# A change to a kernel

A Trainium2 kernel in raw Bass. Each change is traced through the code before it is run; then its result is given, and at the end why.

## The inputs

From the reference program:

~~~python
kernel_name = 'mk_early_fusion_d2_tok_img1024_r4_2afa81'
~~~

The reference program's inputs, by name, type and shape:

~~~text
x: float32 [8, 256, 256, 1]
txt: float32 [8, 32, 256]
L0_tok_Wa: float32 [1024, 1]
L0_tok_ba: float32 [1]
L0_tok_Wd1: float32 [3072, 3]
L0_tok_bd1: float32 [3]
L0_tok_Wd2: float32 [12288, 3]
L0_tok_bd2: float32 [3]
L0_tok_Wd3: float32 [49152, 3]
L0_tok_bd3: float32 [3]
L0_attn_Wq: float32 [256, 256]
L0_attn_bq: float32 [256]
L0_attn_Wk: float32 [256, 256]
L0_attn_bk: float32 [256]
L0_attn_Wv: float32 [256, 256]
L0_attn_bv: float32 [256]
L0_ffn_router_weight: float32 [8, 256]
L0_ffn_correction_bias: float32 [8]
L0_ffn_w_gate: float32 [8, 256, 128]
L0_ffn_w_up: float32 [8, 256, 128]
L0_ffn_w_down: float32 [8, 128, 256]
L0_ffn_sw_gate: float32 [256, 128]
L0_ffn_sw_up: float32 [256, 128]
L0_ffn_sw_down: float32 [128, 256]
L1_attn_Wq: float32 [256, 256]
L1_attn_bq: float32 [256]
L1_attn_Wk: float32 [64, 256]
L1_attn_bk: float32 [64]
L1_attn_Wv: float32 [64, 256]
L1_attn_bv: float32 [64]
L1_attn_Wo: float32 [256, 256]
L1_attn_bo: float32 [256]
L1_ffn_gate_w: float32 [8, 256]
L1_ffn_lb_bias: float32 [8]
L1_ffn_expert_gate_w: float32 [8, 128, 256]
L1_ffn_expert_up_w: float32 [8, 128, 256]
L1_ffn_expert_down_w: float32 [8, 256, 128]
L1_ffn_shared_gate_w: float32 [256, 256]
L1_ffn_shared_up_w: float32 [256, 256]
L1_ffn_shared_down_w: float32 [256, 256]
~~~

## The kernel

This version passes the check below. Parts that the changes do not touch are left out, as marked.

~~~python
from contextlib import ExitStack
import concourse.bass as bass
from concourse import mybir
ALU = mybir.AluOpType
ACT = mybir.ActivationFunctionType
AX_X = mybir.AxisListType.X
F32 = mybir.dt.float32
F32R = mybir.dt.float32r
ds = bass.ds
P = 128
IMGS = 8
RG = P // IMGS
SIDE = 256
D = 256
KC = D // P
ROWS = SIDE // RG
TXT_T = 2
NT = ROWS + TXT_T
TOK = NT * P
POS = TOK // IMGS
GT = 3
NG = NT // GT
GW = GT * P
REST = NT - GT
NE = 8
LN_EPS = 1e-5
BIG = 3.0e38
NGQ, HPG, HD = 4, 4, 16
HQ = HPG * POS
KT = 96
NKT = POS // KT
CW = 384
NCH = NGQ * NKT * (HQ // CW)
NU = NCH // 2
RING = 12
NS = NGQ * HQ // P
MROW = 96
NAV = NGQ * NKT
WCOLS = {0: (9 * KC * P, 9 * KC * P, 9 * D), 1: (10 * KC * P, 10 * KC * P, 10 * D)}
def wait(eng, sem, value):
    if isinstance(value, int) and value <= 0:
        return
    eng.wait_ge(sem, value)
class Own:
    def __init__(self, eng, sem):
        self.eng, self.sem, self.n, self.base = eng, sem, 0, 0
    def __call__(self, ins):
        ins.then_inc(self.sem, 1)
        self.n += 1
    def settle(self):
        self.eng.wait_ge(self.sem, self.base + self.n)
    def loop(self, lo, hi, per, body):
        start = self.base + self.n
        with self.eng.Fori(lo, hi) as i:
            self.base, self.n = start + (i - lo) * per, 0
            body(i)
            assert self.n == per, (self.n, per)
        self.base, self.n = start + (hi - lo) * per, 0
def build(nc, A, out):
# ... lines 60 to 63 left out
    def at(name, shape, dt, off):
        size = 4
        for n in shape[1:]:
            size *= n
        assert off % 32 == 0 and off + size <= end, (name, off, size, end)
        return nc.alloc_sbuf_tensor_at(name, shape, dt, offset=off)
    def keep(name, shape, dt=F32):
        size = 4
        for n in shape[1:]:
            size *= n
        t = at(name, shape, dt, top[0])
        top[0] += (size + 31) // 32 * 32
        return t
    h = keep("h", [P, NT, D])
    xTh = keep("xTh", [P, KC, TOK], F32R)
    xTl = keep("xTl", [P, KC, TOK], F32R)
    ident = keep("ident", [P, P])
    same_img = keep("same_img", [P, P])
    far_mask = keep("far_mask", [P, P])
# ... lines 83 to 102 left out
    def seq(name, shape, dt=F32, cur=o):
        size = 4
        for n in shape[1:]:
            size *= n
        t = at(name, shape, dt, cur[0])
        cur[0] += (size + 31) // 32 * 32
        return t
    NLV = 3
# ... lines 111 to 134 left out
    FW = 3 * 10 * D * 4
# ... lines 136 to 148 left out
    PT = seq("PT", [P, GT, P], cur=wk)
# ... lines 150 to 160 left out
    def w_part(t, L, part):
        ne = 9 + L
        a = sum(WCOLS[L][:part])
        v = t[:, a:a + WCOLS[L][part]]
        return v.rearrange("p (e k i) -> p e k i", e=ne, k=KC) if part < 2 else v.rearrange("p (e d) -> p e d", e=ne)
# ... lines 166 to 172 left out
    t3 = seq("t3", [P, NT, NE], cur=fk)
    tot = seq("tot", [P, 2 * NE], cur=fk)
    hk = [fk[0]]
    sg = seq("sg", [P, 2, GW], cur=hk)
    aa = seq("aa", [P, 2, GW], cur=hk)
    ah = seq("ah", [P, 2, GW], F32R, cur=hk)
    al = seq("al", [P, 2, GW], F32R, cur=hk)
    k1 = [R1]
    QS = [seq(f"QS{p}", [P, NGQ * HQ], F32R, cur=k1) for p in range(2)]
    KS = [seq(f"KS{p}", [P, NGQ * POS], F32R, cur=k1) for p in range(2)]
    PR = seq("PR", [P, RING, CW], cur=k1)
    VA = [seq(f"VA{p}", [P, NKT, NGQ, 32], cur=k1) for p in range(2)]
    qf = [seq(f"qf{p}", [P, 3, POS], cur=k1) for p in range(2)]
    qh = seq("qh", [P, 3, POS], F32R, cur=k1)
    ql = seq("ql", [P, 3, POS], F32R, cur=k1)
    MX = seq("MX", [P, P], cur=k1)
    Mh = seq("Mh", [NS, P], F32R, cur=k1)
    Ml = seq("Ml", [NS, P], F32R, cur=k1)
    xn1 = at("xn1", [P, 2, GT, D], F32, k1[0])
    yr = [seq(f"yr{p}", [P, NGQ, POS], cur=k1) for p in range(2)]
    SW = NGQ * HPG * POS // P
    sm = seq("sm", [P, SW], cur=k1)
    rec = seq("rec", [P, SW], cur=k1)
    neg1 = at("neg1", [2, NGQ * POS], F32, k1[0])
    assert k1[0] >= R1 + 3 * FW
    yT = seq("yT", [P, NGQ // 2, TOK], cur=k1)
    ak = [max(k1[0], o[0], wk[0], hk[0])]
    recb = at("recb", [P, NGQ, POS], F32, ak[0])
    a1raw = seq("a1raw", [P, KC, 3 * P], cur=ak)
    lgT = seq("lgT", [NE, 2, GW], cur=ak)
    assert ak[0] - 4 * NGQ * POS >= max(k1[0], o[0], wk[0], hk[0])
    xnp = at("xnp", [P, 2, GT, D], F32, ak[0])
    a1h = seq("a1h", [P, KC, 3 * P], F32R, cur=ak)
# ... lines 206 to 208 left out
    PS = ctx.enter_context(nc.psum_tensor("PS", [P, 8, 512], F32))
    scrH = nc.dram_tensor("scrH", (IMGS, P, 3, POS), F32, kind="Internal").ap()
    scrL = nc.dram_tensor("scrL", (IMGS, P, 3, POS), F32, kind="Internal").ap()
    scrS = nc.dram_tensor("scrS", (IMGS, HPG, NGQ, POS), F32, kind="Internal").ap()
    scrR = nc.dram_tensor("scrR", (IMGS, HPG, NGQ, POS), F32, kind="Internal").ap()
    scrM = nc.dram_tensor("scrM", (IMGS, 2, NS, P), F32, kind="Internal").ap()
    S = {}
    def sem(name):
        if name not in S:
            S[name] = ctx.enter_context(nc.semaphore(name))
        return S[name]
    names = """d_x d_txt d_const d_wd d_wd0 d_wd1 d_wd2 d_bias d_qkv d_small d_w0 d_w1 d_a1 d_wo d_out
        dve_own act_own pool_own var_ready std_ready rstd_ready
        pool_hi dots_ready dots_sum wex_in wex_ready wts_ready dsc_ready img_done
        const_pool qkv_hi qkv_split rw_split0 rw_split1
        b_xn b_T b_hi b_x b_qk b_dqk b_aqk b_qs b_hb b_v b_vev b_d2 b_dm b_exp b_pt b_ptev b_av b_res
        w_hi0 w_split0 w_hi1 w_split1
        e_const e_a1h e_a1 e_bo
        e_pr e_prev e_split e_out e_in0 e_in1 e_vt e_va e_s e_mx e_mT e_msplit e_mout e_min
        e_st e_exp e_avt e_yr e_so e_sums e_ro e_rb e_rec e_y e_yt e_sb e_yl e_hi3
        g_wo g_res""".split()
    for n in names:
        sem(n)
    for c in "cep":
        for n in ("xn", "T", "hi", "lo"):
            sem(f"{c}_{n}")
    for L in range(2):
        for n in ("lg", "lgT", "lgt", "st", "sig", "lraw", "tot", "sum", "cmb", "gu", "silu", "mul", "ah", "al", "dn", "acc"):
            sem(f"f{L}_{n}")
    assert len(S) < 200, len(S)
    s = S
    block = ctx.enter_context(nc.Block())
    def group_ps(bank):
        return PS[:, bank:bank + 2, :].rearrange("p b (t c) -> p (b t) c", t=2)[:, 0:GT, :]
    def img(t, i):
        return t.rearrange("p (j c) -> p j c", j=NT)[:, :, ds(i * RG, RG)]
    @block.sync
    def _(sp):
        for n in range(2):
            sp.dma_start(x_in[:, n * 8:n * 8 + 8, :], A["x"][:, n * 8:n * 8 + 8, :]).then_inc(s["d_x"], 16)
        sp.dma_start(h[:, ROWS:NT, :], A["txt"]).then_inc(s["d_txt"], 16)
        for n, t in enumerate((ident, same_img, far_mask)):
            sp.dma_start(t[:, :], A["consts"][:, n, :]).then_inc(s["d_const"], 16)
        sp.dma_start(spread[:, :, :], A["spread"]).then_inc(s["d_const"], 16)
# ... lines 253 to 267 left out
        def minus_ones(p):
            sp.dma_start(KS[p][MROW:MROW + 2, :].bitcast(F32), neg1[:, :]).then_inc(s["d_wo"], 16)
        def stack_out(i):
            sp.wait_ge(s["e_split"], 3 * (i + 1))
            sp.dma_start(scrH[ds(i, 1)].rearrange("o p m q -> (o p) m q"), qh[:, :, :].bitcast(F32)).then_inc(s["e_out"], 16)
            sp.dma_start(scrL[ds(i, 1)].rearrange("o p m q -> (o p) m q"), ql[:, :, :].bitcast(F32)).then_inc(s["e_out"], 16)
        def stack_in(i, p, m):
            if m == 0:
                sp.wait_ge(s["e_out"], 32 * (i + 1))
            if not (isinstance(i, int) and i < 2):
                sp.wait_ge(s["e_st"], (i - 2) * NU + NU // 2 * (m + 1))
            for n, src in enumerate((scrH, scrH, scrL)):
                sp.dma_start(QS[p][n * HD:n * HD + HD, m * 8 * POS:(m + 1) * 8 * POS].bitcast(F32).rearrange("d (h q) -> d h q", h=8),
                             src[ds(i, 1), :, m, :].rearrange("o (h d) q -> d (o h) q", d=HD)).then_inc(s[f"e_in{m}"], 16)
            for n, src in enumerate((scrH, scrL, scrH)):
                sp.dma_start(KS[p][n * HD:n * HD + HD, m * 2 * POS:(m + 1) * 2 * POS].bitcast(F32).rearrange("d (g q) -> d g q", g=2),
                             src[ds(i, 1), m * 2 * HD:(m + 1) * 2 * HD, 2, :].rearrange("o (g d) q -> d (o g) q", d=HD)).then_inc(s[f"e_in{m}"], 16)
        def max_rows(i, p):
            sp.wait_ge(s["e_msplit"], i + 1)
            for n, src in enumerate((Mh, Ml)):
                sp.dma_start(scrM[ds(i, 1), n].rearrange("o c r -> (o c) r"), src[:, :].bitcast(F32)).then_inc(s["e_mout"], 16)
            sp.wait_ge(s["e_mout"], 32 * (i + 1))
            sp.dma_start(QS[p][MROW:MROW + 2, :].bitcast(F32), scrM[ds(i, 1)].rearrange("o n c r -> (o n) (c r)")).then_inc(s["e_min"], 16)
        def turn(it, p, pr, sp_, st):
            if pr:
                stack_out(it)
                stack_in(it, p, 0)
            if sp_:
                max_rows(it - 1, 1 - p)
            if pr:
                stack_in(it, p, 1)
        sp.wait_ge(s["e_const"], 3)
        turn(0, 0, True, False, False)
        sp.wait_ge(s["e_const"], 4)
        minus_ones(0)
        minus_ones(1)
        turn(1, 1, True, True, False)
        turn(2, 0, True, True, True)
        turn(3, 1, True, True, True)
        with sp.Fori(2, 4) as r:
            turn(2 * r, 0, True, True, True)
            turn(2 * r + 1, 1, True, True, True)
        turn(8, 0, False, True, True)
        sp.wait_ge(s["e_st"], NU * IMGS)
        sp.wait_ge(s["e_rb"], 16 * 2 * HPG * (IMGS - 1))
        sp.dma_start(W_raw[1][:, :], A["w1"]).then_inc(s["d_w1"], 16)
        with sp.Fori(0, NG) as g:
            sp.wait_ge(s["f1_acc"], 10 * (g + 1))
            sp.dma_start(out[:, ds(g * GT, GT), :], h[:, ds(g * GT, GT), :]).then_inc(s["d_out"], 16)
        sp.wait_ge(s["d_out"], 16 * NG)
    @block.gpsimd
    def _(pool):
        own = Own(pool, s["pool_own"])
        nc.gpsimd.memset(ones[:, :], 1.0).then_inc(s["const_pool"], 1)
        nc.gpsimd.memset(minus_half[:, :], -0.5).then_inc(s["const_pool"], 1)
        nc.gpsimd.memset(cmb[:, :, :], 1.0).then_inc(s["const_pool"], 1)
        def root(g):
            z = slice(g * GT, g * GT + GT)
            pool.wait_ge(s["var_ready"], 6 + g + 1)
            nc.gpsimd.tensor_tensor(rstd[:, z], mt[:, 0, z], minus_half[:, 0:1].broadcast_to([P, GT]), ALU.pow).then_inc(s["rstd_ready"], 1)
        pool.wait_ge(s["const_pool"], 3)
        pool.wait_ge(s["d_x"], 32)
        xv = x_in[:, :, :].rearrange("p r (c t) -> p r c t", t=2)
        own(nc.gpsimd.tensor_tensor(hi[0][:, :, :], xv[:, :, :, 0], xv[:, :, :, 1], ALU.subtract))
        own.settle()
        hv = hi[0][:, :, :].rearrange("p (r t) c -> p r t c", t=2)
        nc.gpsimd.tensor_tensor(det[0][:, 1], hv[:, :, 0, :], hv[:, :, 1, :], ALU.add)
        nc.gpsimd.tensor_tensor(det[0][:, 2], hv[:, :, 0, :], hv[:, :, 1, :], ALU.subtract).then_inc(s["pool_hi"], 1)
        pool.wait_ge(s["qkv_hi"], 1)
        nc.gpsimd.tensor_tensor(qkv_l[:, :, :, :], qkv_raw[:, :, :, :], qkv_h[:, :, :, :].bitcast(F32), ALU.subtract).then_inc(s["qkv_split"], 1)
        pool.wait_ge(s["d_small"], 16 * 8)
        pool.wait_ge(s["qkv_hi"], 2)
        for L in range(2):
            nc.gpsimd.tensor_tensor(rwl[L][:, :, :], rw[L][:, :, :], rwh[L][:, :, :].bitcast(F32), ALU.subtract).then_inc(s["rw_split0"], 1)
        n0 = sum(WCOLS[0]) // NG
        def l0(i):
            pool.wait_ge(s["b_aqk"], 2 * i + 1)
            wait(pool, s["b_d2"], i)
            nc.gpsimd.tensor_tensor(qs[:, :], qsq[:, 0], qsq[:, 1], ALU.add)
            pool.wait_ge(s["b_aqk"], 2 * i + 2)
            nc.gpsimd.tensor_tensor(ks[:, :], ksq[:, 0], ksq[:, 1], ALU.add).then_inc(s["b_qs"], 1)
            pool.wait_ge(s["b_xn"], i + 1)
            for t in range(GT):
                nc.gpsimd.tensor_tensor(h[:, ds(i * GT + t, 1), :].squeeze(1), h[:, ds(i * GT + t, 1), :].squeeze(1), bv0[:, :], ALU.add).then_inc(s["b_hb"], 1)
            pool.wait_ge(s["w_hi0"], i + 1)
            nc.gpsimd.tensor_tensor(W_l[0][:, ds(i * n0, n0)], W_raw[0][:, ds(i * n0, n0)], W_h[0][:, ds(i * n0, n0)].bitcast(F32), ALU.subtract).then_inc(s["w_split0"], 1)
        l0(0)
        with pool.Fori(1, NG) as i:
            l0(i)
        pool.wait_ge(s["e_a1h"], 1)
        nc.gpsimd.tensor_tensor(a1l[:, :, :], a1raw[:, :, :], a1h[:, :, :].bitcast(F32), ALU.subtract).then_inc(s["e_a1"], 1)
        pool.wait_ge(s["f0_acc"], NG * 9)
        nc.gpsimd.memset(neg1[:, :], -1.0).then_inc(s["e_const"], 1)
        nc.gpsimd.memset(MX[:, :], 0.0).then_inc(s["e_const"], 1)
        def zeros(p):
            own(nc.gpsimd.memset(QS[p][:, :].bitcast(F32), 0.0))
            own(nc.gpsimd.memset(KS[p][:, :].bitcast(F32), 0.0))
            own.settle()
            pool.sem_inc(s["e_const"], 1)
        zeros(0)
        zeros(1)
        def low_halves(it, p):
            for m in range(3):
                pool.wait_ge(s["e_hi3"], 3 * it + m + 1)
                if m == 0:
                    wait(pool, s["e_out"], 32 * it)
                nc.gpsimd.tensor_tensor(ql[:, m], qf[p][:, m], qh[:, m].bitcast(F32), ALU.subtract).then_inc(s["e_split"], 1)
        low_halves(0, 0)
        for p in range(2):
            own(nc.gpsimd.memset(VA[p][:, :, :, :], 0.0))
        own.settle()
        for p in range(2):
            own(nc.gpsimd.memset(VA[p][0:KT, :, 0::2, HD:HD + 1], 1.0))
            own(nc.gpsimd.memset(VA[p][0:KT, :, 1::2, 0:1], 1.0))
        own(nc.gpsimd.memset(recb[:, :, :], 0.0))
        own.settle()
        pool.sem_inc(s["e_const"], 1)
        own(nc.gpsimd.memset(PR[96:P, :, :], 0.0))
        own.settle()
        pool.sem_inc(s["e_const"], 1)
        low_halves(1, 1)
        pool.wait_ge(s["e_xn"], NG)
        with pool.Fori(0, NT) as j:
            nc.gpsimd.tensor_tensor(h[:, ds(j, 1), :].squeeze(1), h[:, ds(j, 1), :].squeeze(1), bo1[:, :], ALU.add).then_inc(s["e_bo"], 1)
        def divide(it, p):
            i = it - 3
            pool.wait_ge(s["e_rb"], 16 * 2 * HPG * (i + 1))
            nc.gpsimd.tensor_tensor(recb[:, :, :], yr[1 - p][:, :, :], recb[:, :, :], ALU.mult).then_inc(s["e_y"], 1)
            pool.wait_ge(s["e_y"], i + 1)
            for q in range(NGQ // 2):
                nc.gpsimd.tensor_tensor(img(yT[:, q, :], i), recb[:, 2 * q, :].rearrange("p (j c) -> p j c", j=NT),
                                        recb[:, 2 * q + 1, :].rearrange("p (j c) -> p j c", j=NT), ALU.add).then_inc(s["e_yt"], 1)
        low_halves(2, 0)
# ... lines 401 to 407 left out
        for it in range(8, 10):
# ... lines 409 to 412 left out
        for g in range(NG):
# ... lines 414 to 416 left out
            pool.wait_ge(s["w_hi1"], g + 1)
            nc.gpsimd.tensor_tensor(W_l[1][:, z], W_raw[1][:, z], W_h[1][:, z].bitcast(F32), ALU.subtract).then_inc(s["w_split1"], 1)
    @block.scalar
    def _(act):
        A_ = nc.scalar.activation
# ... lines 422 to 442 left out
        def std(a, n):
            roots[0] += 1
            act.wait_ge(s["var_ready"], roots[0])
            A_(rstd[:, a:a + n], mt[:, 0, a:a + n], ACT.Sqrt).then_inc(s["std_ready"], 1)
        std(0, GT)
        n0 = sum(WCOLS[0]) // NG
        def ln_hi(i):
            act.wait_ge(s["b_T"], i + 1)
            wait(act, s["b_v"], i)
            A_(xwh[:, :, :].rearrange("p k (t c) -> p t k c", t=GT), group_ps(2).rearrange("p t (k c) -> p t k c", k=KC), ACT.Copy).then_inc(s["b_hi"], 1)
        def l0(i, prev, cur, nxt):
# ... lines 454 to 469 left out
            if cur:
                if isinstance(i, int) and i == 0:
                    act.wait_ge(s["d_w0"], 16)
                A_(W_h[0][:, ds(i * n0, n0)], W_raw[0][:, ds(i * n0, n0)], ACT.Copy).then_inc(s["w_hi0"], 1)
                act.wait_ge(s["b_dm"], i + 1)
                wait(act, s["b_pt"], i)
# ... lines 476 to 487 left out
        def high(c, g, bank):
            act.wait_ge(s[f"{c}_T"], g + 1)
            A_(xTh[:, :, ds(g * GW, GW)].rearrange("p k (t c) -> p t k c", t=GT), group_ps(bank).rearrange("p t (k c) -> p t k c", k=KC), ACT.Copy).then_inc(s[f"{c}_hi"], 1)
        def logits(L, g, b, bank):
            act.wait_ge(s[f"f{L}_lg"], g + 1)
            A_(lgT[:, b], PS[0:NE, bank, 0:GW], ACT.Copy).then_inc(s[f"f{L}_lgT"], 1)
        def prep(c, off, L=None):
            for g in range(NG):
                high(c, g, g % 2 * 2 + off)
                if g == 1:
                    std(REST, GT)
                if L is not None and g:
                    logits(L, g - 1, (g - 1) % 2, 6)
            if L is not None:
                logits(L, NG - 1, 1, 6)
        def sigmoid(L, bank):
            if L == 0:
                act.wait_ge(s["f0_lgt"], NG)
                A_(sc[:, :, :], PS[:, bank, 0:NT * NE].rearrange("p (j e) -> p j e", e=NE), ACT.Sigmoid).then_inc(s["f0_sig"], 1)
            else:
                act.wait_ge(s["f1_lraw"], 1)
                A_(sc[:, :, :], sc[:, :, :], ACT.Sigmoid).then_inc(s["f1_sig"], 1)
        def experts(L, gu):
            ne = 9 + L
            def body(r):
                for k in range(gu * ne):
                    n = r * (gu * ne) + k
                    b = k % 2
                    act.wait_ge(s[f"f{L}_gu"], n + 1)
                    A_(sg[:, b], PS[:, b, 0:GW], ACT.Silu).then_inc(s[f"f{L}_silu"], 1)
                    act.wait_ge(s[f"f{L}_mul"], n + 1)
                    wait(act, s[f"f{L}_dn"], n - 1)
                    A_(ah[:, b], aa[:, b], ACT.Copy).then_inc(s[f"f{L}_ah"], 1)
# ... lines 521 to 530 left out
        prep("e", 0)
        def turn(it, p):
            for U in range(NU):
                if live(it, 2):
                    i = it - 2
                    if U == 0 and isinstance(it, int) and it == 2:
                        act.wait_ge(s["e_const"], 6)
                    act.wait_ge(s["e_st"], i * NU + U + 1)
                    old = (2 * U + 1 - RING) // 3
                    wait(act, s["e_avt"], i * NAV + old + 1)
                    c0 = (2 * U) % RING
                    b = 2 * (U % 2)
                    A_(PR[0:KT, c0:c0 + 2, :], PS[0:KT, b:b + 2, 0:CW], ACT.Exp).then_inc(s["e_exp"], 1)
                if U in PR_U and live(it, 0):
                    m = PR_U.index(U)
                    act.wait_ge(s["e_prev"], 3 * it + m + 1)
                    if m == 0:
                        wait(act, s["e_out"], 32 * it)
                    A_(qh[:, m], qf[p][:, m], ACT.Copy).then_inc(s["e_hi3"], 1)
                if U == VT_U and live(it, 1):
                    if isinstance(it, int) and it == 1:
                        act.wait_ge(s["e_const"], 5)
                    act.wait_ge(s["e_vt"], it)
                    wait(act, s["e_avt"], (it - 2) * NAV)
                    for kt in range(NKT):
                        ins = A_(VA[1 - p][0:KT, kt, :, :].rearrange("p (a x) (b d) -> p a (x b) d", x=2, b=2)[:, :, 0:4:3, :],
                                 PS[0:KT, 7, kt * P + 64:kt * P + P].rearrange("p (a b d) -> p a b d", a=2, b=2), ACT.Copy)
                    ins.then_inc(s["e_va"], 1)
                for k, g in y_at(U):
                    if live(it, k):
                        y_raw(it - k, g, p ^ (k % 2), k)
                if live(it, 3) and not last_image(it - 3):
                    i = it - 3
                    if U in SUM_U:
                        b = SUM_U.index(U)
                        act.wait_ge(s["e_yr"], NGQ * (i + 1))
                        r = 0 if b else HD
                        act.dma_start(scrS[ds(i, 1), :, b::2].rearrange("o h g q -> (o h) g q"), yr[1 - p][r:P:32, b::2, :]).then_inc(s["e_so"], 16)
                    if U == SM_U:
                        act.wait_ge(s["e_so"], 32 * (i + 1))
                        wait(act, s["e_rec"], i)
                        act.dma_start(sm[:, :], scrS[ds(i, 1)].rearrange("o h g q -> (o h g q)").rearrange("(p c) -> p c", c=SW)).then_inc(s["e_sums"], 16)
                    if U == RO_U:
                        act.wait_ge(s["e_rec"], i + 1)
                        act.dma_start(scrR[ds(i, 1)].rearrange("o h g q -> (o h g q)").rearrange("(p c) -> p c", c=SW), rec[:, :]).then_inc(s["e_ro"], 16)
                    if U in RB_U:
                        hh, b = divmod(RB_U.index(U), 2)
                        if U == RB_U[0]:
                            act.wait_ge(s["e_ro"], 16 * (i + 1))
                            wait(act, s["e_yt"], NGQ // 2 * i)
                        r = 32 * hh + HD * b
                        act.dma_start(recb[r:r + HD, b::2, :], scrR[ds(i, 1), hh, b::2].broadcast_to([HD, NGQ // 2, POS])).then_inc(s["e_rb"], 16)
        def y_raw(i, g, p, k):
            act.wait_ge(s["e_avt"], NAV * i + NKT * (g + 1))
            if k == 2:
                wait(act, s["e_y"], i - 1)
            A_(yr[p][:, g], PS[:, 6, 0:POS], ACT.Copy).then_inc(s["e_yr"], 1)
        for it in range(4):
            turn(it, it % 2)
# ... lines 590 to 592 left out
        for it in range(8, 11):
# ... lines 594 to 609 left out
    def _(dve):
        V = nc.vector
        own = Own(dve, s["dve_own"])
# ... lines 613 to 626 left out
        def invert(a, n):
            roots[0] += 1
            dve.wait_ge(s["std_ready"], roots[0])
            own(V.reciprocal(rstd[:, a:a + n], rstd[:, a:a + n]))
            own.settle()
        dve.wait_ge(s["d_x"], 32)
        src = x_in[:, :, :]
# ... lines 634 to 668 left out
        own.settle()
        V.tensor_tensor(e3, l3, wmx[:, :].unsqueeze(2).broadcast_to([P, 3, 3]), ALU.subtract).then_inc(s["wex_in"], 1)
        dve.wait_ge(s["wex_ready"], 1)
        own(V.tensor_reduce(wsm[:, 0:3], e3, AX_X, ALU.add))
# ... lines 673 to 700 left out
        def bn(j, tile):
            return V.bn_stats(stats[:, ds(j, 1), :].squeeze(1), tile)
# ... lines 703 to 706 left out
        def normalise(dst, j):
            return V.tensor_scalar(dst, h[:, ds(j, 1), :].squeeze(1), mv[:, ds(j, 1), 0:1].squeeze(1),
                                   rstd[:, ds(j, 1)], ALU.subtract, ALU.mult)
        def xn_group(i):
            wait(dve, s["b_T"], i)
            for t in range(GT):
                ins = normalise(xn[:, t], i * GT + t)
            ins.then_inc(s["b_xn"], 1)
        def ln_lo(i):
            dve.wait_ge(s["b_hi"], i + 1)
            V.tensor_tensor(xwl[:, :, :].rearrange("p k (t c) -> p t k c", t=GT), group_ps(2).rearrange("p t (k c) -> p t k c", k=KC),
                            xwh[:, :, :].rearrange("p k (t c) -> p t k c", t=GT).bitcast(F32), ALU.subtract).then_inc(s["b_x"], 1)
        def l0(i, prev, cur, nxt):
            if nxt:
# ... lines 721 to 776 left out
        def xn_(c, g, buf):
            for t in range(GT):
                ins = normalise(buf[:, t], g * GT + t)
            ins.then_inc(s[f"{c}_xn"], 1)
        def low(c, g, bank):
            dve.wait_ge(s[f"{c}_hi"], g + 1)
            V.tensor_tensor(xTl[:, :, ds(g * GW, GW)].rearrange("p k (t c) -> p t k c", t=GT), group_ps(bank).rearrange("p t (k c) -> p t k c", k=KC),
                            xTh[:, :, ds(g * GW, GW)].rearrange("p k (t c) -> p t k c", t=GT).bitcast(F32), ALU.subtract).then_inc(s[f"{c}_lo"], 1)
        def prep(c, buf, off):
            for g in range(NG):
                low(c, g, g % 2 * 2 + off)
                if g + 2 == NG - 1:
                    invert(REST, GT)
                if g + 2 < NG:
                    xn_(c, g + 2, buf[:, g % 2])
# ... lines 792 to 861 left out
        def experts(L, gu, before_last=None):
            ne = 9 + L
            per = gu * ne
            def gated(n, k):
                b = k % 2
                dve.wait_ge(s[f"f{L}_silu"], n + 1)
                wait(dve, s[f"f{L}_ah"], n - 1)
                V.tensor_tensor(aa[:, b], sg[:, b], PS[:, 2 + b, 0:GW], ALU.mult).then_inc(s[f"f{L}_mul"], 1)
            def low(n, k):
                b = k % 2
                dve.wait_ge(s[f"f{L}_ah"], n + 1)
                wait(dve, s[f"f{L}_dn"], n - 1)
                V.tensor_tensor(al[:, b], aa[:, b], ah[:, b].bitcast(F32), ALU.subtract).then_inc(s[f"f{L}_al"], 1)
            def tile_stats(n, g, t):
                dve.wait_ge(s["f0_acc"], n + 1 - t)
                bn(g * GT + t, h[:, ds(g * GT + t, 1), :].squeeze(1)).then_inc(s["f0_st"], 1)
            def accumulate(n, g, e, k):
                b = 4 + 2 * (k % 2)
                dve.wait_ge(s[f"f{L}_dn"], n + 1)
                wait(dve, s[f"f{L}_acc"], n)
                for t in range(GT):
                    hj = h[:, ds(g * GT + t, 1), :].squeeze(1)
                    ins = V.scalar_tensor_tensor(out=hj, in0=PS[:, b + t // 2, (t % 2) * D:(t % 2) * D + D],
                                                 scalar=cmb[:, ds(g * GT + t, 1), e:e + 1].squeeze(1), in1=hj, op0=ALU.mult, op1=ALU.add)
                ins.then_inc(s[f"f{L}_acc"], 1)
            def body(r, first=False):
                for k in range(per):
                    n = r * per + k
                    gated(n, k)
                    g = r * gu + (k - 2) // ne
                    if not first or k >= 2:
                        m = n - 2
                        kk = (k - 2) % per
                        accumulate(m, g, (k - 2) % ne, kk)
                    low(n, k)
                    if L == 0 and (k - 2) % ne < GT and (not first or k >= 2 + ne):
                        tile_stats(n - 3, g - 1, (k - 2) % ne)
            assert per % 2 == 0
# ... lines 900 to 902 left out
            for k in (per, per + 1):
                n = (NG // gu - 1) * per + k
                accumulate(n - 2, NG - 1, (k - 2) % ne, k - 2)
                if before_last is not None and k == per:
                    before_last()
            dve.wait_ge(s[f"f{L}_acc"], NG * ne)
        def ahead(c, buf):
            invert(0, REST)
            xn_(c, 0, buf[:, 0])
            xn_(c, 1, buf[:, 1])
# ... lines 913 to 918 left out
        def before_last():
            dve.wait_ge(s["f0_st"], REST)
            moments(0, REST)
            ahead("e", xn1)
        experts(0, 2, before_last)
        for t in range(GT):
            own(bn(REST + t, h[:, REST + t, :]))
        own.settle()
        moments(REST, GT)
        prep("e", xn1, 0)
        def turn(it, p):
            for U in range(NU):
                sc_ = [(k, c) for k, c in s_at(U) if live(it, k)]
                def reduce_max():
                    if not sc_:
                        return
                    k, c = sc_.pop(0)
                    i = it - k
                    dve.wait_ge(s["e_s"], NS * i + c + 1)
                    if c == 0:
                        wait(dve, s["e_mT"], i)
                    V.tensor_reduce(MX[:, c:c + 1], PS[:, max_bank(it, c), 0:POS], AX_X, ALU.max).then_inc(s["e_mx"], 1)
                reduce_max()
                if U in PR_U and live(it, 0):
                    m = PR_U.index(U)
                    dve.wait_ge(s["e_pr"], 3 * it + m + 1)
                    wait(dve, s["e_split"], 3 * (it - 1))
                    if m == 2:
                        wait(dve, s["e_vt"], it - 1)
                    V.tensor_scalar(qf[p][:, m], PS[:, project_bank(it, m), 0:POS], bq1[:, m:m + 1], (0.25, 0.25, 1.0)[m], ALU.add, ALU.mult).then_inc(s["e_prev"], 1)
                if U == MT_U and live(it, 1):
                    i = it - 1
                    dve.wait_ge(s["e_mT"], i + 1)
                    wait(dve, s["e_mout"], 32 * i)
                    own(V.tensor_copy(Mh[:, :], PS[0:NS, 7, 0:P]))
                    own.settle()
                    V.tensor_tensor(Ml[:, :], PS[0:NS, 7, 0:P], Mh[:, :].bitcast(F32), ALU.subtract).then_inc(s["e_msplit"], 1)
                if U == REC_U and live(it, 3) and not last_image(it - 3):
                    i = it - 3
                    dve.wait_ge(s["e_sums"], 16 * (i + 1))
                    wait(dve, s["e_ro"], 16 * i)
                    V.reciprocal(rec[:, :], sm[:, :]).then_inc(s["e_rec"], 1)
                for g in last_at(it, U):
                    b = (qf[0][:, 0], qf[0][:, 1], qf[0][:, 2], qf[1][:, 0])[g]
                    if g == 0:
                        dve.wait_ge(s["e_split"], 3 * IMGS)
                    dve.wait_ge(s["e_sb"], g + 1)
                    own(V.reciprocal(b, PS[:, 7, 0:POS]))
                    own.settle()
                    dve.wait_ge(s["e_yr"], NGQ * (IMGS - 1) + g + 1)
                    V.scalar_tensor_tensor(out=b, in0=yr[(IMGS - 1) % 2][:, g], scalar=halves[:, g % 2:g % 2 + 1], in1=b, op0=ALU.mult, op1=ALU.mult)\
                        .then_inc(s["e_yl"], 1)
                    if g % 2:
                        a = (qf[0][:, 0], qf[0][:, 2])[g // 2]
                        dve.wait_ge(s["e_yl"], g + 1 + g // 2)
                        V.tensor_tensor(img(yT[:, g // 2, :], IMGS - 1), a.rearrange("p (j c) -> p j c", j=NT), b.rearrange("p (j c) -> p j c", j=NT), ALU.add)\
                            .then_inc(s["e_yl"], 1)
                reduce_max()
        for it in range(4):
            turn(it, it % 2)
        own.loop(2, 4, 2, lambda r: (turn(2 * r, 0), turn(2 * r + 1, 1)))
        for it in range(8, 11):
            turn(it, it % 2)
        dve.wait_ge(s["e_bo"], NT)
        dve.wait_ge(s["e_pr"], 3 * IMGS)
        for g in range(NG + 1):
            if g < NG:
                z = slice(g * GT, g * GT + GT)
                dve.wait_ge(s["g_wo"], g + 1)
                V.tensor_tensor(h[:, z, :], group_ps(2 * (g % 2)), h[:, z, :], ALU.add).then_inc(s["g_res"], 1)
                dve.wait_ge(s["g_res"], g + 1)
                for t in range(GT):
                    own(bn(g * GT + t, h[:, g * GT + t, :]))
                own.settle()
                moments(g * GT, GT)
            if g >= 1:
# ... lines 995 to 999 left out
        experts(1, 3)
    @block.tensor
    def _(pe):
        M = nc.tensor.matmul
        def split3(out_, pairs, start=True, stop=True):
            n = len(pairs)
            for c, (wh, wl, xh, xl) in enumerate(pairs):
                M(out_, wh, xh, start=(start and c == 0), stop=False)
                M(out_, wl, xh, start=False, stop=False)
                ins = M(out_, wh, xl, start=False, stop=(stop and c == n - 1))
            return ins
        def warm_up(n):
            for _ in range(n):
                M(PS[:, 6, 0:GW].rearrange("p (t c) -> p t c", t=GT), ones[:, :], same_img[:, :].unsqueeze(1).broadcast_to([P, GT, P]), start=True, stop=True)
# ... lines 1014 to 1016 left out
        def transposes(i):
            pe.wait_ge(s["b_xn"], i + 1)
            wait(pe, s["b_dqk"], 2 * i)
            for t in range(GT):
                for k in range(KC):
                    c = (t % 2) * D + k * P
                    ins = nc.tensor.transpose(PS[:, 2 + t // 2, c:c + P], xn[:, t, k * P:k * P + P], ident[:, :])
            ins.then_inc(s["b_T"], 1)
        def l0(i, prev, cur, nxt):
# ... lines 1026 to 1075 left out
        def transpose_group(c, g, buf, bank):
            pe.wait_ge(s[f"{c}_xn"], g + 1)
            for t in range(GT):
                for k in range(KC):
                    at_ = (t % 2) * D + k * P
                    ins = nc.tensor.transpose(PS[:, bank + t // 2, at_:at_ + P], buf[:, t, k * P:k * P + P], ident[:, :])
            ins.then_inc(s[f"{c}_T"], 1)
        def router(L, c, g, bank):
            pe.wait_ge(s[f"{c}_lo"], g + 1)
            pe.wait_ge(s[f"{c}_hi"], g + 1)
            wait(pe, s[f"f{L}_lgT"], g)
            split3(PS[0:NE, bank, 0:GW], [(rwh[L][:, k], rwl[L][:, k], xTh[:, k, ds(g * GW, GW)], xTl[:, k, ds(g * GW, GW)]) for k in range(KC)])\
                .then_inc(s[f"f{L}_lg"], 1)
        def router_back(L, g, b, bank):
            pe.wait_ge(s[f"f{L}_lgT"], g + 1)
            for t in range(GT):
                c = (g * GT + t) * NE
                ins = nc.tensor.transpose(PS[:, bank, c:c + NE], lgT[:, b, t * P:t * P + P], ident[0:NE, 0:NE])
            ins.then_inc(s[f"f{L}_lgt"], 1)
        def prep(c, buf, off, L=None):
            def two(r, first=False):
                for b in range(2):
                    g = 2 * r + b
                    if not first:
                        pe.wait_ge(s[f"{c}_lo"], g - 1)
                    transpose_group(c, g, buf[:, b], 2 * b + off)
                    if L is not None and not (first and b == 0):
                        router(L, c, g - 1, 6)
                    if L is not None and not first:
                        router_back(L, g - 2, b, 7)
# ... lines 1106 to 1115 left out
        def experts(L, gu):
# ... lines 1117 to 1121 left out
            def gate_up(n, g, e, k):
                b = k % 2
                wait(pe, s[f"f{L}_mul"], n - 1)
                xs = [(xTh[:, c, ds(g * GW, GW)], xTl[:, c, ds(g * GW, GW)]) for c in range(KC)]
                split3(PS[:, b, 0:GW], [(Gh[:, e, c], Gl[:, e, c], *xs[c]) for c in range(KC)])
                split3(PS[:, 2 + b, 0:GW], [(Uh[:, e, c], Ul[:, e, c], *xs[c]) for c in range(KC)]).then_inc(s[f"f{L}_gu"], 1)
            def down(n, e, k):
                b = k % 2
                pe.wait_ge(s[f"f{L}_al"], n + 1)
                wait(pe, s[f"f{L}_acc"], n - 1)
                for t in range(GT):
                    c = slice(t * P, t * P + P)
                    ins = split3(PS[:, 4 + 2 * b + t // 2, (t % 2) * D:(t % 2) * D + D], [(ah[:, b, c], al[:, b, c], Dh[:, e], Dl[:, e])])
                ins.then_inc(s[f"f{L}_dn"], 1)
            def body(r, first=False):
                for k in range(per):
                    n = r * per + k
                    gate_up(n, r * gu + k // ne, k % ne, k)
                    if L == 1 and first and k == 0:
                        pe.wait_ge(s["f1_tot"], 1)
                        M(PS[:, 5, 0:2 * NE], ones[:, :], tot[:, :], start=True, stop=True).then_inc(s["f1_sum"], 1)
                    if not first or k >= 1:
                        down(n - 1, (k - 1) % ne, (k - 1) % per)
            body(0, True)
# ... lines 1146 to 1152 left out
        prep("e", xn1, 0)
        last = [None]
        def wait_misc():
            if last[0] is not None:
                wait(pe, s[last[0][0]], last[0][1])
        def project(i, m, it):
            if not early(it):
                wait_misc()
            split3(PS[:, project_bank(it, m), 0:POS].rearrange("p (j c) -> p j c", j=NT),
                   [(a1h[:, k, m * P:m * P + P], a1l[:, k, m * P:m * P + P], img(xTh[:, k, :], i), img(xTl[:, k, :], i)) for k in range(KC)]).then_inc(s["e_pr"], 1)
            if project_bank(it, m) == 7:
                last[0] = ("e_prev", 3 * i + m + 1)
        def turn(it, p):
            for U in range(NU):
                sc_ = [(k, c) for k, c in s_at(U) if live(it, k)]
                def score_max():
                    if not sc_:
                        return
                    k, c = sc_.pop(0)
                    i = it - k
                    q = p ^ (k % 2)
                    if c % (NS // 2) == 0:
                        pe.wait_ge(s[f"e_in{c // (NS // 2)}"], 16 * 6 * (i + 1))
                    wait(pe, s["e_mx"], NS * i + c - (3 if early(it) else 1))
                    M(PS[:, max_bank(it, c), 0:POS], QS[q][0:MROW, c * P:c * P + P], KS[q][0:MROW, c // 9 * POS:c // 9 * POS + POS],
                      start=True, stop=True).then_inc(s["e_s"], 1)
                if live(it, 2):
                    i = it - 2
                    if U == 0:
                        pe.wait_ge(s["e_min"], 16 * (i + 1))
                        if isinstance(it, int) and it == 2:
                            pe.wait_ge(s["d_wo"], 48)
                            pe.wait_ge(s["e_mx"], NS + S_LEAD)
                            pe.wait_ge(s["e_prev"], 3 * 2)
                    wait(pe, s["e_exp"], i * NU + U - 1)
                    for n in (2 * U, 2 * U + 1):
                        g, kt, cc = n // 9, n % 9 // 3, n % 3
                        ins = M(PS[0:KT, n % 4, 0:CW], KS[p][:, g * POS + kt * KT:g * POS + kt * KT + KT],
                                QS[p][:, g * HQ + cc * CW:g * HQ + cc * CW + CW], start=True, stop=True)
                    ins.then_inc(s["e_st"], 1)
                score_max()
                for k, m in av_at(U):
                    if live(it, k):
                        values(it - k, m, p ^ (k % 2))
                if U in PR_U and live(it, 0):
                    project(it, PR_U.index(U), it)
                if U == VT_U and live(it, 1):
                    pe.wait_ge(s["e_prev"], 3 * it)
                    wait_misc()
                    for kt in range(NKT):
                        ins = nc.tensor.transpose(PS[0:KT, 7, kt * P:kt * P + P], qf[1 - p][:, 2, kt * KT:kt * KT + KT], ident[:, :])
                    ins.then_inc(s["e_vt"], 1)
                    last[0] = ("e_va", it)
                for g in last_at(it, U):
                    pe.wait_ge(s["e_yr"], NGQ * (IMGS - 1) + g + 1)
                    if g:
                        pe.wait_ge(s["e_yl"], g + g // 2)
                    else:
                        wait_misc()
                    M(PS[:, 7, 0:POS], spread[:, g % 2], yr[(IMGS - 1) % 2][:, g], start=True, stop=True).then_inc(s["e_sb"], 1)
                if U == MT_U and live(it, 1):
                    pe.wait_ge(s["e_mx"], NS * it)
                    wait_misc()
                    nc.tensor.transpose(PS[:, 7, 0:P], MX[:, :], ident[:, :]).then_inc(s["e_mT"], 1)
                    last[0] = ("e_msplit", it)
                score_max()
        def values(i, m, p):
            g, kt = m // NKT, m % NKT
            pe.wait_ge(s["e_exp"], i * NU + (3 * m + 2) // 2 + 1)
            if m == 0:
                pe.wait_ge(s["e_va"], i + 1)
            if kt == 0:
                wait(pe, s["e_yr"], NGQ * i + g)
            c0 = (3 * m) % RING
            for hh in range(HPG):
                ins = M(PS[32 * hh:32 * hh + 32, 6, 0:POS], VA[p][:, kt, g, :],
                        PR[:, c0:c0 + 3, :].rearrange("p c w -> p (c w)")[:, hh * POS:hh * POS + POS],
                        start=(kt == 0), stop=(kt == NKT - 1), tile_position=(0, 32 * hh))
            ins.then_inc(s["e_avt"], 1)
        pe.wait_ge(s["e_a1"], 1)
        pe.wait_ge(s["e_lo"], NG)
        pe.wait_ge(s["e_hi"], NG)
        for it in range(4):
            turn(it, it % 2)
        with pe.Fori(2, 4) as r:
            last[0] = ("e_msplit", 2 * r - 1)
            turn(2 * r, 0)
            turn(2 * r + 1, 1)
        last[0] = ("e_msplit", 7)
        for it in range(8, 11):
            turn(it, it % 2)
        warm_up(3)
        pe.wait_ge(s["e_yt"], NGQ // 2 * (IMGS - 1))
        pe.wait_ge(s["e_yl"], NGQ + 2)
        for g in range(NG + 3):
            if g < NG:
                wait(pe, s["g_res"], g - 1)
                for t in range(GT):
                    j = g * GT + t
                    b = 2 * (g % 2) + t // 2
                    for q in range(NGQ // 2):
                        ins = M(PS[:, b, (t % 2) * D:(t % 2) * D + D], yT[:, q, j * P:j * P + P], wo[:, q, :], start=(q == 0), stop=(q == NGQ // 2 - 1))
                ins.then_inc(s["g_wo"], 1)
            if 1 <= g <= NG:
                wait(pe, s["p_lo"], g - 1)
                transpose_group("p", g - 1, xnp[:, (g - 1) % 2], 4)
            if g >= 3:
                router_back(1, g - 3, (g - 3) % 2, 7)
            if 2 <= g < NG + 2:
                router(1, "p", g - 2, 6)
        pe.wait_ge(s["w_split1"], NG)
        experts(1, 3)
    ctx.close()
PR_U = [0, 1, 2]
VT_U = 3
MT_U = 13
SUM_U, SM_U, REC_U, RO_U, RB_U = [2, 3], 5, 7, 8, list(range(10, 18))
S_LEAD = 10
def s_at(U):
    c = S_LEAD + 2 * U
    return [(1, c), (1, c + 1)] if c < NS else [(0, c - NS), (0, c - NS + 1)]
def av_at(U):
    at = [(3 * m + 2) // 2 + 2 for m in range(NAV)]
    return [(3, m) for m in range(NAV) if at[m] == U + NU] + [(2, m) for m in range(NAV) if at[m] == U]
def y_at(U):
    return [(k, m // NKT) for k, m in av_at(U) if m % NKT == NKT - 1]
def last_image(i):
    return isinstance(i, int) and i == IMGS - 1
def last_at(it, U):
    if not isinstance(it, int) or it < IMGS + 1:
        return []
    return [g for k in (2, 3) if last_image(it - k) for kk, g in y_at(U - 2) if kk == k]
def early(it):
    return isinstance(it, int) and it < 2
def max_bank(it, c):
    return (4, 5, 0, 1)[c % 4] if early(it) else 4 + c % 2
def project_bank(it, m):
    return (2, 3, 7)[m] if early(it) else 7
def live(it, back):
    return not isinstance(it, int) or 0 <= it - back < IMGS
def kernel(x, txt, L0_tok_Wa, L0_tok_ba, L0_tok_Wd1, L0_tok_bd1, L0_tok_Wd2, L0_tok_bd2, L0_tok_Wd3, L0_tok_bd3,
           L0_attn_Wq, L0_attn_bq, L0_attn_Wk, L0_attn_bk, L0_attn_Wv, L0_attn_bv,
# ... lines 1295 to 1301 left out
    from concourse.bass_utils import run_bass_kernel_spmd
    f = lambda a: np.asarray(a)
    arr = {}
    arr["x"] = f(x).reshape(P, ROWS, SIDE)
# ... lines 1306 to 1319 left out
    def rows_in(w):
        return w.reshape(KC, P, w.shape[-1]).transpose(1, 0, 2)
# ... lines 1322 to 1329 left out
    def ffn(gate, up, down):
        ge = lambda w: w.reshape(w.shape[0], KC, P, P).transpose(2, 0, 1, 3).reshape(P, -1)
        return np.concatenate([ge(gate), ge(up), down.transpose(1, 0, 2).reshape(P, -1)], 1)
# ... lines 1333 to 1344 left out
    for name, a in arr.items():
        a = np.ascontiguousarray(a)
        ins["in_" + name] = a
        A[name] = nc.dram_tensor("in_" + name, a.shape, mybir.dt.from_np(a.dtype), kind="ExternalInput").ap()
    out = nc.dram_tensor("out_tokens", (P, NT, D), F32, kind="ExternalOutput").ap()
# ... lines 1350 to 1356 left out
~~~

## The check

Each version is built for the chip and then run in the instruction-level simulator with its race detector on. The run must end, and the outputs must be finite and agree with the reference within bounds. A version can fail by a data race, a semaphore race, a deadlock, NaN or inf, wrong values, a read of memory that it has not written, or a refusal by the build. The simulator fills memory that was never written with NaN and refuses most reads of bytes that still belong to an earlier tile. The race detector takes semaphore waits and drains, with what follows from them, as order. Queue order serves between TensorE's matmuls and transposes, except in the row-tile case below; on another engine it does not order a compute instruction's write after an earlier compute instruction's read, whatever the distance. It also counts as data races, when nothing orders them, two engines on one PSUM bank and 32-partition quadrant, reads included; two matmuls from different row tiles of one tiling mode into one bank and quadrant; and two Pool instructions in which different Q7 cores both read or both write the same 16 partitions, the cores being counted from each operand's start partition. A wait on an engine's compute instruction covers its earlier compute instructions. Most reads of SBUF or PSUM bytes last written under another tensor's name are refused, padding included.

## Change 1, to the kernel above

~~~diff
--- before.py
+++ after.py
@@ -35,6 +35,7 @@
 RING = 12
 NS = NGQ * HQ // P
 MROW = 96
+NSH = NS // 2
 NAV = NGQ * NKT
 WCOLS = {0: (9 * KC * P, 9 * KC * P, 9 * D), 1: (10 * KC * P, 10 * KC * P, 10 * D)}
 def wait(eng, sem, value):
@@ -185,9 +186,9 @@
     qf = [seq(f"qf{p}", [P, 3, POS], cur=k1) for p in range(2)]
     qh = seq("qh", [P, 3, POS], F32R, cur=k1)
     ql = seq("ql", [P, 3, POS], F32R, cur=k1)
-    MX = seq("MX", [P, P], cur=k1)
-    Mh = seq("Mh", [NS, P], F32R, cur=k1)
-    Ml = seq("Ml", [NS, P], F32R, cur=k1)
+    MX = seq("MX", [P, 2, P], cur=k1)
+    Mh = seq("Mh", [NSH, 2, P], F32R, cur=k1)
+    Ml = seq("Ml", [NSH, 2, P], F32R, cur=k1)
     xn1 = at("xn1", [P, 2, GT, D], F32, k1[0])
     yr = [seq(f"yr{p}", [P, NGQ, POS], cur=k1) for p in range(2)]
     SW = NGQ * HPG * POS // P
@@ -224,7 +225,7 @@
         b_xn b_T b_hi b_x b_qk b_dqk b_aqk b_qs b_hb b_v b_vev b_d2 b_dm b_exp b_pt b_ptev b_av b_res
         w_hi0 w_split0 w_hi1 w_split1
         e_const e_a1h e_a1 e_bo
-        e_pr e_prev e_split e_out e_in0 e_in1 e_vt e_va e_s e_mx e_mT e_msplit e_mout e_min
+        e_pr e_prev e_split e_out e_in0 e_in1 e_vt e_va e_s e_mx e_mT e_msplit e_mout e_min0 e_min10 e_min1
         e_st e_exp e_avt e_yr e_so e_sums e_ro e_rb e_rec e_y e_yt e_sb e_yl e_hi3
         g_wo g_res""".split()
     for n in names:
@@ -282,18 +283,24 @@
             for n, src in enumerate((scrH, scrL, scrH)):
                 sp.dma_start(KS[p][n * HD:n * HD + HD, m * 2 * POS:(m + 1) * 2 * POS].bitcast(F32).rearrange("d (g q) -> d g q", g=2),
                              src[ds(i, 1), m * 2 * HD:(m + 1) * 2 * HD, 2, :].rearrange("o (g d) q -> d (o g) q", d=HD)).then_inc(s[f"e_in{m}"], 16)
-        def max_rows(i, p):
-            sp.wait_ge(s["e_msplit"], i + 1)
+        def max_rows(i, p, b):
+            sp.wait_ge(s["e_msplit"], 2 * i + b + 1)
             for n, src in enumerate((Mh, Ml)):
-                sp.dma_start(scrM[ds(i, 1), n].rearrange("o c r -> (o c) r"), src[:, :].bitcast(F32)).then_inc(s["e_mout"], 16)
-            sp.wait_ge(s["e_mout"], 32 * (i + 1))
-            sp.dma_start(QS[p][MROW:MROW + 2, :].bitcast(F32), scrM[ds(i, 1)].rearrange("o n c r -> (o n) (c r)")).then_inc(s["e_min"], 16)
+                sp.dma_start(scrM[ds(i, 1), n, b * NSH:(b + 1) * NSH].rearrange("o c r -> (o c) r"), src[:, b].bitcast(F32)).then_inc(s["e_mout"], 16)
+            sp.wait_ge(s["e_mout"], 32 * (2 * i + b + 1))
+            sp.dma_start(QS[p][MROW:MROW + 2, b * NSH * P:(b + 1) * NSH * P].bitcast(F32),
+                         scrM[ds(i, 1), :, b * NSH:(b + 1) * NSH].rearrange("o n c r -> (o n) (c r)")).then_inc(s[f"e_min{b}"], 16)
         def turn(it, p, pr, sp_, st):
             if pr:
                 stack_out(it)
+                if early(it):
+                    stack_in(it, p, 0)
+            if sp_:
+                max_rows(it - 1, 1 - p, 0)
+            if pr and not early(it):
                 stack_in(it, p, 0)
             if sp_:
-                max_rows(it - 1, 1 - p)
+                max_rows(it - 1, 1 - p, 1)
             if pr:
                 stack_in(it, p, 1)
         sp.wait_ge(s["e_const"], 3)
@@ -358,7 +365,7 @@
         nc.gpsimd.tensor_tensor(a1l[:, :, :], a1raw[:, :, :], a1h[:, :, :].bitcast(F32), ALU.subtract).then_inc(s["e_a1"], 1)
         pool.wait_ge(s["f0_acc"], NG * 9)
         nc.gpsimd.memset(neg1[:, :], -1.0).then_inc(s["e_const"], 1)
-        nc.gpsimd.memset(MX[:, :], 0.0).then_inc(s["e_const"], 1)
+        nc.gpsimd.memset(MX[:, :, :], 0.0).then_inc(s["e_const"], 1)
         def zeros(p):
             own(nc.gpsimd.memset(QS[p][:, :].bitcast(F32), 0.0))
             own(nc.gpsimd.memset(KS[p][:, :].bitcast(F32), 0.0))
@@ -935,9 +942,9 @@
                     k, c = sc_.pop(0)
                     i = it - k
                     dve.wait_ge(s["e_s"], NS * i + c + 1)
-                    if c == 0:
-                        wait(dve, s["e_mT"], i)
-                    V.tensor_reduce(MX[:, c:c + 1], PS[:, max_bank(it, c), 0:POS], AX_X, ALU.max).then_inc(s["e_mx"], 1)
+                    if c % NSH == 0:
+                        wait(dve, s["e_mT"], 2 * i - 1 + c // NSH)
+                    V.tensor_reduce(MX[:, c // NSH, c % NSH:c % NSH + 1], PS[:, max_bank(it, c), 0:POS], AX_X, ALU.max).then_inc(s["e_mx"], 1)
                 reduce_max()
                 if U in PR_U and live(it, 0):
                     m = PR_U.index(U)
@@ -946,13 +953,13 @@
                     if m == 2:
                         wait(dve, s["e_vt"], it - 1)
                     V.tensor_scalar(qf[p][:, m], PS[:, project_bank(it, m), 0:POS], bq1[:, m:m + 1], (0.25, 0.25, 1.0)[m], ALU.add, ALU.mult).then_inc(s["e_prev"], 1)
-                if U == MT_U and live(it, 1):
-                    i = it - 1
-                    dve.wait_ge(s["e_mT"], i + 1)
-                    wait(dve, s["e_mout"], 32 * i)
-                    own(V.tensor_copy(Mh[:, :], PS[0:NS, 7, 0:P]))
+                if U in MT_U and live(it, 1):
+                    i, b = it - 1, MT_U.index(U)
+                    dve.wait_ge(s["e_mT"], 2 * i + b + 1)
+                    wait(dve, s["e_mout"], 32 * (2 * i + b - 1))
+                    own(V.tensor_copy(Mh[:, b], PS[0:NSH, 7, 0:P]))
                     own.settle()
-                    V.tensor_tensor(Ml[:, :], PS[0:NS, 7, 0:P], Mh[:, :].bitcast(F32), ALU.subtract).then_inc(s["e_msplit"], 1)
+                    V.tensor_tensor(Ml[:, b], PS[0:NSH, 7, 0:P], Mh[:, b].bitcast(F32), ALU.subtract).then_inc(s["e_msplit"], 1)
                 if U == REC_U and live(it, 3) and not last_image(it - 3):
                     i = it - 3
                     dve.wait_ge(s["e_sums"], 16 * (i + 1))
@@ -976,7 +983,7 @@
                 reduce_max()
         for it in range(4):
             turn(it, it % 2)
-        own.loop(2, 4, 2, lambda r: (turn(2 * r, 0), turn(2 * r + 1, 1)))
+        own.loop(2, 4, 4, lambda r: (turn(2 * r, 0), turn(2 * r + 1, 1)))
         for it in range(8, 11):
             turn(it, it % 2)
         dve.wait_ge(s["e_bo"], NT)
@@ -1179,11 +1186,13 @@
                 if live(it, 2):
                     i = it - 2
                     if U == 0:
-                        pe.wait_ge(s["e_min"], 16 * (i + 1))
+                        pe.wait_ge(s["e_min0"], 16 * (i + 1))
                         if isinstance(it, int) and it == 2:
                             pe.wait_ge(s["d_wo"], 48)
                             pe.wait_ge(s["e_mx"], NS + S_LEAD)
                             pe.wait_ge(s["e_prev"], 3 * 2)
+                    if U == NU // 2:
+                        pe.wait_ge(s["e_min1"], 16 * (i + 1))
                     wait(pe, s["e_exp"], i * NU + U - 1)
                     for n in (2 * U, 2 * U + 1):
                         g, kt, cc = n // 9, n % 9 // 3, n % 3
@@ -1210,11 +1219,12 @@
                     else:
                         wait_misc()
                     M(PS[:, 7, 0:POS], spread[:, g % 2], yr[(IMGS - 1) % 2][:, g], start=True, stop=True).then_inc(s["e_sb"], 1)
-                if U == MT_U and live(it, 1):
-                    pe.wait_ge(s["e_mx"], NS * it)
+                if U in MT_U and live(it, 1):
+                    b = MT_U.index(U)
+                    pe.wait_ge(s["e_mx"], NS * (it - 1) + NSH * (b + 1))
                     wait_misc()
-                    nc.tensor.transpose(PS[:, 7, 0:P], MX[:, :], ident[:, :]).then_inc(s["e_mT"], 1)
-                    last[0] = ("e_msplit", it)
+                    nc.tensor.transpose(PS[:, 7, 0:P], MX[:, b], ident[:, :]).then_inc(s["e_mT"], 1)
+                    last[0] = ("e_msplit", 2 * (it - 1) + b + 1)
                 score_max()
         def values(i, m, p):
             g, kt = m // NKT, m % NKT
@@ -1235,10 +1245,10 @@
         for it in range(4):
             turn(it, it % 2)
         with pe.Fori(2, 4) as r:
-            last[0] = ("e_msplit", 2 * r - 1)
+            last[0] = ("e_msplit", 2 * (2 * r - 1))
             turn(2 * r, 0)
             turn(2 * r + 1, 1)
-        last[0] = ("e_msplit", 7)
+        last[0] = ("e_msplit", 14)
         for it in range(8, 11):
             turn(it, it % 2)
         warm_up(3)
@@ -1265,8 +1275,8 @@
     ctx.close()
 PR_U = [0, 1, 2]
 VT_U = 3
-MT_U = 13
-SUM_U, SM_U, REC_U, RO_U, RB_U = [2, 3], 5, 7, 8, list(range(10, 18))
+MT_U = [5, 13]
+SUM_U, SM_U, REC_U, RO_U, RB_U = [1, 2], 4, 7, 8, list(range(10, 18))
 S_LEAD = 10
 def s_at(U):
     c = S_LEAD + 2 * U
~~~

### Trace

1. Hunks in order:
 - `NSH = NS // 2` is added.
 - `MX`, `Mh`, `Ml` gain a middle dimension of 2, and the last two shrink to NSH partitions.
 - Semaphore `e_min` becomes `e_min0 e_min10 e_min1`.
 - `max_rows` takes a half `b`; the SP `turn` places half 0 before a late `stack_in(..., 0)` and half 1 after it.
 - The `MX` memset covers three dims.
 - DVE: `MX` column index, `e_mT` wait, `MT_U` split, and `own.loop` count 2 to 4.
 - PE: `e_min0`/`e_min1` waits, a transpose per half, `last[0]` values.
 - Constants: `MT_U = [5, 13]`, `SUM_U` [1, 2], `SM_U` 4.

2. Numbers: ROWS 16, NT 18, POS 288, HQ 1152, NS 36, NSH 18, NU 18, NAV 12. One half of the max rows is 18 * 128 = 2304 columns, which is two groups of HQ. Unit U computes chunks n = 2U, 2U+1 with g = n // 9; U = 8 ends at n = 17 (g 1) and U = 9 starts at n = 18 (g 2). The wait on `e_min1` at `U == NU // 2` = 9 thus comes exactly before the first read of half 1.

3. Is half 0 complete at U = 5? `s_at` gives c = 10 + 2U for image it-1: U = 3 gives 16, 17, and U = 4 gives 18, 19. PE waits for `NS * (it - 1) + NSH * (b + 1)`; for it = 2 this is 54, the reduction of c = 17 of image 1. At U = 13, b = 1 gives 72, all 36 columns. Columns 18 and up land in `MX[:, 1]`, so the transpose of `MX[:, 0]` never meets a concurrent write.

4. Overwriting `MX`: the DVE waits for `2 * i - 1 + c // NSH`. Image i, c = 0 needs transpose half 0 of image i-1, count 2(i-1)+1 = 2i-1. c = 18 needs half 1 of image i-1, count 2i. Both agree. For i = 0 the values are -1 and 0, skipped by `value <= 0`. For image 5, c = 0 runs at turn 5, U = 13 and waits for 9, reached at turn 5, U = 5. No cycle.

5. `Mh`/`Ml` reuse: the last read of half b was the DMA of image i-1, complete at 32 * (2(i-1)+b+1) = 32 * (2i+b-1), the value waited for. Could a later DMA pair fill that count early? SP waits for `32 * (2 * i + b + 1)` inside each `max_rows` before it issues the next pair, so only one pair is in flight. The read of `Mh[:, b]` after its copy has `own.settle()`. Two copies per turn, two turns per loop trip, and no `last_at` entries for a register `it`: 4, matching `own.loop(2, 4, 4, ...)`.

6. Bank 7. Late turns: project at U 0-2, V transpose at U 3, max transposes at U 5 and 13. At U = 5 `wait_misc` waits for `e_va` = it, so the ScalarE read is over. It then sets `e_msplit` to 2(it-1)+1, waited for at U = 13, which sets 2(it-1)+2. The next turn's project waits for that. After turn 3 it is 6; in the loop r = 2 gives 2 * 3 = 6, and r = 3 gives 10, the end of turn 5. Before turn 8 the value is 14, and turn 7 ends at 2*6+2 = 14. Turn 8 ends at 16; turns 9 and 10 have no max transpose, and `last_at(9)` is U 8, 12, 17. The guard for PSUM must be by bank and quadrant, as the Trainium skill's PSUM page says, and these waits cover it. The matmuls of `values` go to bank 6.

7. DVE against PE at U = 5: DVE reduces c = 20, then waits for `e_mT`. PE issues c = 20, needing `e_mx` up to c = 18 only, then the transpose needing c = 17, then c = 21. ScalarE reaches `e_va` at U = 3 without a DVE event later than U = 3. In turn 1 the early four-bank form waits for even less. No deadlock.

8. SP order for a late turn it. `max_rows(it-1, ., 0)` waits for `e_msplit` 2(it-1)+1 at U = 5. PE reaches that with `e_in1` of image it-1 (c = 18 at U = 4), issued in turn it-1. Then `stack_in(it, p, 0)` waits for `e_st` (it-2)*18+9, the end of U = 8, and supplies `e_in0` for c = 0 at U = 13. Is this issued before SP blocks on half 1? Yes, `max_rows(it - 1, 1 - p, 1)` is later in the queue. `stack_in(it, p, 1)` serves turn it+1, U = 4. Turn 1 is early: `stack_in(1, 1, 0)` precedes both waits. Turn 8 has `pr` False and issues only the two halves.

9. WAR on `QS` rows 96, 97: image it-1 overwrites image it-3's row. Half 0 is covered by SP's own earlier wait in `stack_in(it-1, ., 0)` on (it-3)*18+9, half 1 by the one on (it-3)*18+18. The first writes follow `zeros`, waited for as `e_const` 3 and 4. The max matmuls read only rows 0 to 95.

10. Semaphore race on `e_min0`: image i+1's increment follows `e_msplit` of turn i+2, U = 5, after PE's wait at turn i+2, U = 0. `e_min1` for image i+1 follows U = 13, after the wait at U = 9. The DMA page asks for the full 16 with no other DMA able to fill it; this holds.

11. DRAM side: the write to `scrM[i, n, 18b:18b+18]` is [18, 128], as is `src[:, b]`. The read gives [2, 2304] with n step 4608 and a contiguous tail, matching `QS[p][96:98, ...]`. The size-1 `o` merges into c by having one element. SP waits for `e_mout` before reading back.

12. ScalarE moves: at U = 1 the loop over `y_at(1)` emits `y_raw` for k = 3, g = 3 (m = 11 at unit 19 = NU + 1) before the `SUM_U` block, so `e_yr` 4(i+1) is reachable. `b = 0` reads groups 0 and 2, `b = 1` at U = 2 groups 1 and 3. `SM_U` = 4 waits for `e_so` 32(i+1) and `e_rec` i, which protects `sm`. REC at U = 7 still follows.

13. Space: three buffers grow 512 bytes each, 1536 in all. From R1, `Ml` ends at 84480, `yr` at 93696, `rec` at 94016, above 3 * FW = 92160, so that assertion holds. The `recb` assertion is relative and unchanged. `xn1` moves to R1+84480..90624, of the `k1` buffers over `yr` only; `yr` is written from turn 2, after its transposes. Layer 1 weights cover less of `yr` than before. `end` and the persistent list are partly left out; the total cannot be formed, and the growth is small.

14. Semaphores: about 136 names against 200; `e_min10` is unused and harmless. `MX[:, b]` is a fp32 [128, 128] operand, fully written by the memset (reached through `e_const` 3 and the input DMAs) and the reductions. `PS[0:NSH, 7, 0:P]` starts at partition 0, and all its values are finite.

15. Weighing: no fault was found. The riskiest new access is the transpose at U = 5 into bank 7 after the ScalarE V copy, closed by `wait_misc()` on `("e_va", it)`; next is the half 1 read at U = 9, closed by `pe.wait_ge(s["e_min1"], 16 * (i + 1))`. Remaining doubt is the unseen space limit and unseen lines. The forecast is a pass.

Verdict before the run: it passes the check (chance of passing: 88 in 100).

### Result

The version passed the check.

## Why change 1 passed

A near version failed with a semaphore race:

~~~text
SemaphoreRace: SP (I-234) increments semaphore 173:e_min from 16 to 32 and is not ordered after PE (I-7048)'s wait for it >= 16, which can be met by SP (I-229) (incremented it to 16) and also by this update: on hardware the wait may pass after either.
~~~

From that version to this one:

~~~diff
--- before.py
+++ after.py
@@ -226,5 +226,5 @@
         w_hi0 w_split0 w_hi1 w_split1
         e_const e_a1h e_a1 e_bo
-        e_pr e_prev e_split e_out e_in0 e_in1 e_vt e_va e_s e_mx e_mT e_msplit e_mout e_min
+        e_pr e_prev e_split e_out e_in0 e_in1 e_vt e_va e_s e_mx e_mT e_msplit e_mout e_min0 e_min10 e_min1
         e_st e_exp e_avt e_yr e_so e_sums e_ro e_rb e_rec e_y e_yt e_sb e_yl e_hi3
         g_wo g_res""".split()
@@ -290,5 +290,5 @@
             sp.wait_ge(s["e_mout"], 32 * (2 * i + b + 1))
             sp.dma_start(QS[p][MROW:MROW + 2, b * NSH * P:(b + 1) * NSH * P].bitcast(F32),
-                         scrM[ds(i, 1), :, b * NSH:(b + 1) * NSH].rearrange("o n c r -> (o n) (c r)")).then_inc(s["e_min"], 16)
+                         scrM[ds(i, 1), :, b * NSH:(b + 1) * NSH].rearrange("o n c r -> (o n) (c r)")).then_inc(s[f"e_min{b}"], 16)
         def turn(it, p, pr, sp_, st):
             if pr:
@@ -1187,5 +1187,5 @@
                     i = it - 2
                     if U == 0:
-                        pe.wait_ge(s["e_min"], 16 * (2 * i + 1))
+                        pe.wait_ge(s["e_min0"], 16 * (i + 1))
                         if isinstance(it, int) and it == 2:
                             pe.wait_ge(s["d_wo"], 48)
@@ -1193,5 +1193,5 @@
                             pe.wait_ge(s["e_prev"], 3 * 2)
                     if U == NU // 2:
-                        pe.wait_ge(s["e_min"], 16 * (2 * i + 2))
+                        pe.wait_ge(s["e_min1"], 16 * (i + 1))
                     wait(pe, s["e_exp"], i * NU + U - 1)
                     for n in (2 * U, 2 * U + 1):
~~~

The easiest place to break is the count of finished half rows. SP now sends the max rows of an image into `QS[p]` by two DMAs, one per half, and PE waits for them at U = 0 and U = 9 of the image's score turn. The line that keeps it right is `.then_inc(s[f"e_min{b}"], 16)`, with waits on `e_min0` and `e_min1` for `16 * (i + 1)`.

The near version put both halves on `e_min` and waited for `16 * (2 * i + 1)`, which is 16 for image 0. SP issues both halves of image 0 in turn 1, and PE waits only in turn 2. Nothing holds the increment from 16 to 32 until that wait has passed, or until the increment to 16 has been made, which is what the message reports of I-234 and I-7048. I-229 and I-234 are likely the half 0 and half 1 DMAs of image 0.

With two semaphores, the next increment of `e_min0` (image 1) needs `e_msplit` 3. That needs the PE transpose at turn 2, U = 5, behind the U = 0 wait. The next of `e_min1` needs `e_msplit` 4, from U = 13, behind the U = 9 wait.

The deciding rule comes from the message. The skill's DMA page adds that two DMAs in flight on one semaphore can fill a count early.

On a chip. No chip run of this version is shown, and a pass in the simulator leaves that open.

The trace in hindsight. The forecast was right. Step 10 decided it: it orders each half's next increment after PE's wait for the present one, U = 5 after U = 0 and U = 13 after U = 9. The near version lacks this, and does not order the increment to 32 after the one to 16 either. Recounted, the 54 and 72 of step 3, the 9 of step 4, the 4 own increments of step 5, the 6, 10, 14 and 16 of step 6, the 84480, 93696 and 94016 of step 13 and the 136 of step 14 all hold. Step 13 left the space total open because `end` and part of the layout are left out; the passing build settles it. The doubt of step 15 about unseen lines is settled for the checker.

To carry over. When one DMA per item is split into two issued before the consumer waits for the first, check for each wait that the next increment of its semaphore depends on something the waiting engine does after that wait, or is ordered after the increments that the wait counts. If it does neither, as in the near version, a semaphore per half can restore that order, as it does here.
